# A change to a kernel

A Trainium2 kernel in raw Bass. Each change is traced through the code before it is run; then its result is given, and at the end why.

## The inputs

From the reference program:

~~~python
kernel_name = 'mk_macaron_d1_jaxref_r8_5d2a1e'
~~~

The reference program's inputs, by name, type and shape:

~~~text
L0_attn_x: float32 [1, 1024, 256]
L0_attn_Wq: float32 [256, 2048]
L0_attn_Wk: float32 [256, 2048]
L0_attn_Wv: float32 [256, 2048]
L0_attn_Wproj: float32 [2048, 256]
L0_attn_q_rms_w: float32 [128]
L0_attn_k_rms_w: float32 [128]
L0_attn_subln_w: float32 [128]
L0_ffn_gate_w: float32 [8, 256]
L0_ffn_gate_b: float32 [8]
L0_ffn_w1: bfloat16 [8, 176, 256]
L0_ffn_w2: bfloat16 [8, 256, 176]
L0_ffn_w3: bfloat16 [8, 176, 256]
L0_ffn_sw1: bfloat16 [176, 256]
L0_ffn_sw2: bfloat16 [256, 176]
L0_ffn_sw3: bfloat16 [176, 256]
~~~

## The kernel

This version passes the check below.

~~~python
from contextlib import ExitStack
import numpy as np
import concourse.bass as bass
from concourse import mybir
F32 = mybir.dt.float32
F32R = mybir.dt.float32r
BF16 = mybir.dt.bfloat16
ALU = mybir.AluOpType
ACT = mybir.ActivationFunctionType
AX_X = mybir.AxisListType.X
P = 128
EPS = 1e-5
MASKED = 1e30
LN_FLOOR = 60
BANK = 512
def need(engine, semaphore, count):
    if not isinstance(count, int) or count > 0:
        engine.wait_ge(semaphore, count)
def macaron_kernel(nc, x_in, w_qkv, w_proj, q_w, k_w, y_w, gate_w, gate_b, w_up_a, w_up_b, w_down, out):
    T, C = x_in.shape
    H = w_qkv.shape[0]
    D = P
    E = gate_w.shape[1]
    J = w_down.shape[0]
    INTER = J // (E + 1)
    TB = T // P
    CC = C // P
    JT = -(-J // P)
    JPAD = JT * P
    JTAIL = J - (JT - 1) * P
    HB = TB // 2
    HT = T // 2
    assert (T, C, D) == (1024, 256, 128) and HT == BANK
    SLOPE = [2.0 ** (-8.0 / H * (h + 1)) for h in range(2)]
    SLOPE_STEP = 2.0 ** (-8.0 / H * 2)
    QSCALE = -float(D) ** -0.5
    CHUNKS = [[(c, min(4, t + 1 - c)) for c in range(0, t + 1, 4)] for t in range(TB)]
    FIRST = [sum(len(CHUNKS[u]) for u in range(t)) for t in range(TB)]
    NCH = sum(len(c) for c in CHUNKS)
    with ExitStack() as ctx:
        def sb(name, shape, dt=F32):
            return ctx.enter_context(nc.sbuf_tensor(name, shape, dt))
        def sem(name):
            return ctx.enter_context(nc.semaphore(name))
        x = sb("x", [P, TB, C])
        xT_hi = sb("xT_hi", [P, CC, T], F32R)
        xT_lo = sb("xT_lo", [P, CC, T], F32R)
        ident = sb("ident", [P, P])
        ROW_AT = [18, 12, 15, 8, 0, 15, 8, 0]
        srow = sb("srow", [P, 21 * P])
        xn = srow[:, 0:TB * C].rearrange("p (b c) -> p b c", c=C)
        stage_a = srow[:, 0:TB * C].bitcast(BF16)[:, 0:CC * J].rearrange("p (c j) -> p c j", c=CC)
        PAIR_AT = [8, 0, 8, 0]
        pT_hi = sb("pT_hi", [P, 14, 2 * P], F32R)
        pT_lo = sb("pT_lo", [P, 14, 2 * P], F32R)
        qkv = sb("qkv", [P, TB, 3 * D])
        sq = sb("sq", [P, HB, 2 * D])
        qT_hi = sb("qT_hi", [P, 2, T], F32R)
        qT_lo = sb("qT_lo", [P, 2, T], F32R)
        kT = sb("kT", [P, 2, 2, T], F32R)
        kT_hi, kT_lo = kT[:, 0, :, :], kT[:, 1, :, :]
        v_hi = sb("v_hi", [P, 2, TB, D], F32R)
        v_lo = sb("v_lo", [P, 2, TB, D], F32R)
        raw = sb("raw", [P, 2 * (CC * 3 * D + C)])
        wraw = raw[:, 0:2 * CC * 3 * D].rearrange("p (a c d) -> p a c d", a=2, c=CC)
        wpraw = raw[:, 2 * CC * 3 * D:].rearrange("p (a c) -> p a c", a=2)
        stage_d = raw[:, :].bitcast(BF16)[:, 0:JT * C].rearrange("p (t c) -> p t c", t=JT)
        w_hi = sb("w_hi", [P, CC, 3 * D], F32R)
        w_lo = sb("w_lo", [P, CC, 3 * D], F32R)
        wp_hi = sb("wp_hi", [P, C], F32R)
        wp_lo = sb("wp_lo", [P, C], F32R)
        alibi = sb("alibi", [P, 2, T])
        stage_b = alibi[:, :, :].rearrange("p a t -> p (a t)").bitcast(BF16)[:, 0:CC * J].rearrange(
            "p (c j) -> p c j", c=CC)
        yT_hi = sb("yT_hi", [P, T], F32R)
        yT_lo = sb("yT_lo", [P, T], F32R)
        ysq = sb("ysq", [P, T])
        up_a = sb("up_a", [P, CC, JPAD], F32R)
        up_b = sb("up_b", [P, CC, JPAD], F32R)
        down = kT[:, :, :, :].rearrange("p a b t -> p (a b t)")[:, 0:JT * C].rearrange("p (t c) -> p t c", t=JT)
        expert_of = sb("expert_of", [P, JPAD], F32R)
        cwT = qT_hi[:, 0, :]
        gt, eq = (ysq[:, k * TB * E * E:(k + 1) * TB * E * E].rearrange("p (b f) -> p b f", f=E) for k in range(2))
        flat = qkv[:, :, :].rearrange("p b d -> p (b d)")
        ff_s = flat[:, 0:2 * BANK].rearrange("p (r t) -> p r t", r=2)
        ff_m = flat[:, 2 * BANK:4 * BANK].rearrange("p (r t) -> p r t", r=2)
        ff_h = flat[:, 4 * BANK:6 * BANK].rearrange("p (r t) -> p r t", r=2)
        HRING = 3
        hT_hi, hT_lo = (t[:, 0:2 * HRING, :].rearrange("p a t -> p (a t)").rearrange("p (r t) -> p r t", t=BANK)
                        for t in (pT_hi, pT_lo))
        cw_rows = sq[:, :, :].rearrange("p a (r e) -> p (a r) e", e=P)
        expert_f = ysq
        bn = sb("bn", [P, TB, 6])
        mv = sb("mv", [P, TB, 2])
        lnv = sb("lnv", [P, TB])
        rstd = sb("rstd", [P, TB])
        qk_ss = sb("qk_ss", [P, 2, HB * 2])
        qk_ln = sb("qk_ln", [P, 2, HB * 2])
        qk_r = sb("qk_r", [P, 2, HB * 2])
        y_e = sb("y_e", [P, TB])
        y_t = sb("y_t", [P, TB])
        y_ln = sb("y_ln", [P, TB])
        y_f = sb("y_f", [P, TB])
        ones = sb("ones", [P, 1])
        neg_max = sb("neg_max", [P, 2, TB])
        row_sum = sb("row_sum", [P, 2, TB])
        q_w_sb = sb("q_w_sb", [P, 1])
        q_scale = sb("q_scale", [P, 1])
        k_scale = sb("k_scale", [P, 1])
        y_scale = sb("y_scale", [P, 1])
        epst = sb("epst", [P, 1])
        slope_step = sb("slope_step", [P, 1])
        carrier = sb("carrier", [P, 1])
        gw = sb("gw", [P, CC, E])
        gw2 = sb("gw2", [P, CC, 2 * E], F32R)
        gb = sb("gb", [P, TB * E])
        lower = sb("lower", [P, E, E])
        R = {n: sb("r_" + n, [P, TB * E]) for n in
             ("z", "a", "u", "w", "lw", "d", "i", "rd", "v", "sp", "L", "mn", "s", "b")}
        R |= {"rank": R["d"], "cw": R["w"]}
        ps = ctx.enter_context(nc.psum_tensor("ps", [P, 8, BANK], F32))
        PT_BANK, M_BANK = 2, 4
        Y_BANK = (7, 6)
        X_BANK = (6, 7)
        A_BANK, B_BANK, G_BANK, ACC_BANK = 0, 2, 4, 6
        scores = ps[:, 0:2, :].rearrange("p a t -> p (a t)")
        y_sums = ps[:, X_BANK[0], 0:TB]
        s_x = [sem(f"s_x{i}") for i in range(2)]
        s_small = sem("s_small")
        s_in_a, s_in_b, s_in_d = sem("s_in_a"), sem("s_in_b"), sem("s_in_d")
        s_w = [sem(f"s_w{i}") for i in range(2)]
        s_wp = [sem(f"s_wp{i}") for i in range(2)]
        s_expert = sem("s_expert")
        s_out = sem("s_out")
        s_zeroed, s_const = sem("s_zeroed"), sem("s_const")
        s_cwzero, s_cwone = sem("s_cwzero"), sem("s_cwone")
        s_escratch, s_eof, s_dist, s_cast_d = sem("s_escratch"), sem("s_eof"), sem("s_dist"), sem("s_cast_d")
        s_alibi = sem("s_alibi")
        s_sq, s_qkn = sem("s_sq"), sem("s_qkn")
        s_wlo, s_wplo = sem("s_wlo"), sem("s_wplo")
        s_cast_a = sem("s_cast_a")
        s_lnv, s_rstd, s_xThi = sem("s_lnv"), sem("s_rstd"), sem("s_xThi")
        s_rt_act, s_cwhi = sem("s_rt_act"), sem("s_cwhi")
        s_silu, s_hhi = sem("s_silu"), sem("s_hhi")
        s_exp, s_pthi, s_row = sem("s_exp"), sem("s_pthi"), sem("s_row")
        s_qkln, s_qkr, s_xhi, s_vhi = sem("s_qkln"), sem("s_qkr"), sem("s_xhi"), sem("s_vhi")
        s_yhi, s_ysq, s_yln, s_yf = sem("s_yhi"), sem("s_ysq"), sem("s_yln"), sem("s_yf")
        s_whi, s_wphi = sem("s_whi"), sem("s_wphi")
        s_cast_b, s_gw, s_qs = sem("s_cast_b"), sem("s_gw"), sem("s_qs")
        s_bn, s_mv, s_xn, s_xTlo = sem("s_bn"), sem("s_mv"), sem("s_xn"), sem("s_xTlo")
        s_rt_dve, s_cwT = sem("s_rt_dve"), sem("s_cwT")
        s_m, s_h, s_hlo, s_acc = sem("s_m"), sem("s_h"), sem("s_hlo"), sem("s_acc")
        s_ttr, s_ptlo, s_qkss, s_xlo = sem("s_ttr"), sem("s_ptlo"), sem("s_qkss"), sem("s_xlo")
        s_ylo, s_ye, s_yt, s_vlo, s_pjadd = sem("s_ylo"), sem("s_ye"), sem("s_yt"), sem("s_vlo"), sem("s_pjadd")
        s_xtr, s_logit, s_cwtr = sem("s_xtr"), sem("s_logit"), sem("s_cwtr")
        s_a, s_b, s_g, s_down = sem("s_a"), sem("s_b"), sem("s_g"), sem("s_down")
        s_scored, s_pt, s_pv, s_qkv = sem("s_scored"), sem("s_pt"), sem("s_pv"), sem("s_qkv")
        s_xt, s_pj, s_yss = sem("s_xt"), sem("s_pj"), sem("s_yss")
        RT_DVE, RT_ACT = 22, 5
        block = ctx.enter_context(nc.Block())
        KB, QB, KA, QA = range(4)
        def xuse(i, pos):
            return 2 + 4 * i + pos
        def pair_part(pT, t, b0, nb):
            at = PAIR_AT[t // 2] + b0
            return pT[:, at:at + nb, (t % 2) * P:(t % 2 + 1) * P]
        def chunk_bank(t, c, nb):
            return ps[:, PT_BANK + (FIRST[t] + c) % 2, 0:nb * P].rearrange("p (b k) -> p b k", k=P)
        def half_columns(half):
            return slice(half * HT, (half + 1) * HT)
        def run_heads(engine, body):
            for i in (-1, 0, 1):
                body(i, i // 2, i % 2)
            with engine.Fori(1, H // 2 - 1) as it:
                body(2 * it, it, 0)
                body(2 * it + 1, it, 1)
            for i in (H - 2, H - 1, H):
                body(i, i // 2, i % 2)
        def parts(i):
            if not isinstance(i, int):
                return True, True, True, True
            return 0 <= i < H, i + 1 < H, i >= 1, i + 2 < H
        @block.sync
        def _(sp):
            def load_down():
                sp.dma_start(stage_d[:, 0:JT - 1, :],
                             w_down[0:(JT - 1) * P, :].rearrange("(t p) c -> p t c", p=P)).then_inc(s_in_d, 16)
            def load_down_tail():
                sp.dma_start(stage_d[0:JTAIL, JT - 1, :], w_down[(JT - 1) * P:, :]).then_inc(s_in_d, 16)
            sp.dma_start(x[:, 0:HB, :], x_in[0:HT, :].rearrange("(b p) c -> p b c", p=P)).then_inc(s_x[0], 16)
            sp.dma_start(x[:, HB:, :], x_in[HT:, :].rearrange("(b p) c -> p b c", p=P)).then_inc(s_x[1], 16)
            for dst, src in ((gw[:, :, :], gate_w.rearrange("(c p) e -> p c e", p=P)), (gb[:, :], gate_b),
                             (q_w_sb[:, :], q_w), (k_scale[:, :], k_w), (y_scale[:, :], y_w)):
                sp.dma_start(dst, src).then_inc(s_small, 16)
            sp.dma_start(stage_b, w_up_b.rearrange("(c p) j -> p c j", p=P)).then_inc(s_in_b, 16)
            load_down()
            sp.wait_ge(s_zeroed, 3)
            load_down_tail()
            sp.wait_ge(s_xtr, 4)
            sp.dma_start(stage_a, w_up_a.rearrange("(c p) j -> p c j", p=P)).then_inc(s_in_a, 16)
            sp.wait_ge(s_eof, 2)
            sp.dma_start(expert_of[32:32 + E + 1, :].bitcast(F32), expert_of[0:E + 1, :].bitcast(F32)).then_inc(s_expert, 16)
            def load_w(n, slot):
                need(sp, s_wlo, n - 1)
                sp.dma_start(wraw[:, slot, :, :], w_qkv[n, :, :, :]).then_inc(s_w[slot], 16)
            def load_wp(n, slot):
                need(sp, s_wplo, n - 1)
                sp.dma_start(wpraw[:, slot, :], w_proj[n, :, :]).then_inc(s_wp[slot], 16)
            sp.wait_ge(s_cast_d, 1)
            for n in range(2):
                load_w(n, n)
                load_wp(n, n)
            for n in (2, 3):
                load_w(n, n % 2)
            with sp.Fori(2, H // 2) as it:
                for slot in range(2):
                    load_w(2 * it + slot, slot)
                    load_wp(2 * it + slot - 2, slot)
            for n in (H - 2, H - 1):
                load_wp(n, n % 2)
            sp.wait_ge(s_zeroed, 4)
            load_down()
            load_down_tail()
            for half in range(2):
                sp.wait_ge(s_acc, 2 * 3 + 2 * half)
                sp.dma_start(out[half * HT:(half + 1) * HT, :].rearrange("(b p) c -> p b c", p=P),
                             x[:, half * HB:(half + 1) * HB, :]).then_inc(s_out, 16)
            sp.wait_ge(s_out, 32)
        @block.gpsimd
        def _(pool):
            pool.memset(ident[:, :], 0.0).then_inc(s_zeroed, 1)
            pool.wait_ge(s_zeroed, 1)
            pool.affine_select(out=ident[:, :], in_=ident[:, :], compare_op=ALU.not_equal, fill=1.0, base=0,
                               pattern=[[-1, P]], channel_multiplier=1).then_inc(s_const, 1)
            pool.memset(epst[:, :], EPS).then_inc(s_const, 1)
            pool.memset(slope_step[:, :], SLOPE_STEP)
            pool.memset(ones[:, :], 1.0)
            pool.memset(lower[:, :, :], 1.0).then_inc(s_zeroed, 1)
            pool.wait_ge(s_zeroed, 2)
            pool.affine_select(out=lower[:, :, :], in_=lower[:, :, :], compare_op=ALU.is_gt, fill=0.0, base=0,
                               pattern=[[1, E], [-1, E]], channel_multiplier=0).then_inc(s_const, 1)
            pool.memset(up_a[:, :, J:JPAD].bitcast(F32), 0.0)
            pool.memset(up_b[:, :, J:JPAD].bitcast(F32), 0.0)
            pool.memset(stage_d[:, JT - 1, :], 0.0).then_inc(s_zeroed, 1)
            def clear_combine_rows(f):
                need(pool, s_qkss, 2 * H * f)
                pool.memset(cw_rows[:, :, :], 0.0).then_inc(s_cwzero, 1)
                pool.wait_ge(s_cwzero, f + 1)
                for r in (0, 32):
                    last = pool.memset(cw_rows[:, :, r + E:r + E + 1], 1.0)
                last.then_inc(s_cwone, 1)
            clear_combine_rows(0)
            for n, lo in enumerate(range(0, JPAD, T)):
                k = min(T, JPAD - lo)
                need(pool, s_eof, n)
                pool.memset(expert_f[:, 0:k], 1.0).then_inc(s_escratch, 1)
                pool.wait_ge(s_escratch, 2 * n + 1)
                pool.affine_select(out=expert_f[:, 0:k], in_=expert_f[:, 0:k], compare_op=ALU.is_ge, fill=0.0,
                                   base=lo, pattern=[[1, k]], channel_multiplier=-INTER).then_inc(s_escratch, 1)
                pool.wait_ge(s_escratch, 2 * n + 2)
                pool.affine_select(out=expert_of[:, lo:lo + k], in_=expert_f[:, 0:k], compare_op=ALU.is_ge, fill=0.0,
                                   base=INTER - 1 - lo, pattern=[[-1, k]], channel_multiplier=INTER).then_inc(s_eof, 1)
            pool.wait_ge(s_in_d, 32)
            pool.tensor_copy(down[:, :, :], stage_d[:, :, :]).then_inc(s_cast_d, 1)
            pool.wait_ge(s_cast_b, 1)
            dist = alibi[:, 1, :]
            pool.iota(dist, pattern=[[-1, T]], base=T - P, channel_multiplier=1,
                      allow_small_or_imprecise_dtypes=True).then_inc(s_dist, 1)
            pool.wait_ge(s_dist, 1)
            pool.affine_select(out=dist, in_=dist, compare_op=ALU.is_ge, fill=MASKED, base=T - P,
                               pattern=[[-1, T]], channel_multiplier=1).then_inc(s_dist, 1)
            pool.wait_ge(s_dist, 2)
            pool.tensor_scalar(alibi[:, 0, :], dist, SLOPE[0], None, ALU.mult).then_inc(s_alibi, 1)
            pool.tensor_scalar(dist, dist, SLOPE[1], None, ALU.mult).then_inc(s_alibi, 1)
            def split_w(n, slot):
                pool.wait_ge(s_whi, n + 1)
                pool.tensor_tensor(w_lo[:, :, :], wraw[:, slot, :, :], w_hi[:, :, :].bitcast(F32), ALU.subtract)\
                    .then_inc(s_wlo, 1)
            def square_qk(n, half):
                pool.wait_ge(s_row, TB * n + HB * (half + 1))
                need(pool, s_qkss, 2 * n + half)
                qk = qkv[:, half * HB:(half + 1) * HB, 0:2 * D]
                pool.tensor_tensor(sq[:, :, :], qk, qk, ALU.mult).then_inc(s_sq, 1)
            def scale_qk(n, half):
                pool.wait_ge(s_qkr, 2 * n + half + 1)
                qk = qkv[:, half * HB:(half + 1) * HB, 0:2 * D].rearrange("p b (a d) -> p b a d", a=2)
                r = qk_r[:, half, :].rearrange("p (b a) -> p b a", a=2).unsqueeze(3).to_broadcast([P, HB, 2, D])
                pool.tensor_tensor(qk, qk, r, ALU.mult).then_inc(s_qkn, 1)
            split_w(0, 0)
            step_t = slope_step[:, :]
            def body(i, it, par):
                att, nxt, prev, after = parts(i)
                n = i + 1
                if prev and nxt:
                    pool.wait_ge(s_ttr, TB * i)
                    pool.tensor_tensor(alibi[:, 1 - par, :], alibi[:, 1 - par, :], step_t.to_broadcast([P, T]), ALU.mult)\
                        .then_inc(s_alibi, 1)
                if nxt:
                    square_qk(n, 0)
                if prev:
                    pool.wait_ge(s_wphi, i)
                    pool.tensor_tensor(wp_lo[:, :], wpraw[:, 1 - par, :], wp_hi[:, :].bitcast(F32), ALU.subtract)\
                        .then_inc(s_wplo, 1)
                if nxt:
                    scale_qk(n, 0)
                    square_qk(n, 1)
                    scale_qk(n, 1)
                if after:
                    split_w(i + 2, par)
            run_heads(pool, body)
            pool.wait_ge(s_wlo, H)
            pool.wait_ge(s_wplo, H)
            pool.memset(stage_d[:, JT - 1, :], 0.0).then_inc(s_zeroed, 1)
            clear_combine_rows(1)
            pool.wait_ge(s_scored, TB * H)
            pool.wait_ge(s_in_d, 64)
            pool.tensor_copy(down[:, :, :], stage_d[:, :, :]).then_inc(s_cast_d, 1)
        @block.scalar
        def _(act):
            def layer_norm(k):
                act.wait_ge(s_mv, k + 1)
                act.activation(lnv[:, :], mv[:, :, 1], ACT.Ln, bias=epst[:, :]).then_inc(s_lnv, 1)
                act.wait_ge(s_lnv, k + 1)
                act.activation(rstd[:, :], lnv[:, :], ACT.Exp, scale=-0.5).then_inc(s_rstd, 1)
                for half in range(2):
                    for c in range(CC):
                        act.wait_ge(s_xtr, 4 * k + 2 * half + c + 1)
                        act.activation(xT_hi[:, c, half * HT:(half + 1) * HT], ps[:, 2 * half + c, :], ACT.Copy)\
                            .then_inc(s_xThi, 1)
            def ffn(f):
                base = RT_DVE * f
                for n, (name, src, func, scale, after_dve) in enumerate((
                        ("a", "z", ACT.Abs, 1.0, 2), ("u", "a", ACT.Exp, -1.0, 2), ("lw", "w", ACT.Ln, 1.0, 3),
                        ("L", "sp", ACT.Ln, 1.0, 12), ("s", "L", ACT.Exp, 0.5, 14))):
                    act.wait_ge(s_rt_dve, base + after_dve)
                    if n == 1:
                        act.wait_ge(s_rt_act, RT_ACT * f + 1)
                    act.activation(R[name][:, :], R[src][:, :], func, scale=scale).then_inc(s_rt_act, 1)
                act.preload_act_table_set("silu_and_others")
                act.wait_ge(s_cwtr, f + 1)
                act.activation(cwT[:, :], ps[:, G_BANK:G_BANK + 2, :].rearrange("p a t -> p (a t)"), ACT.Copy)\
                    .then_inc(s_cwhi, 1)
                def hi(g):
                    act.wait_ge(s_h, g + 1)
                    need(act, s_down, g - HRING + 1)
                    act.activation(hT_hi[:, g % HRING, :], ff_h[:, g % 2, :], ACT.Copy).then_inc(s_hhi, 1)
                for u in range(2 * JT):
                    g = 2 * JT * f + u
                    act.wait_ge(s_a, g + 1)
                    need(act, s_m, g - 1)
                    act.activation(ff_s[:, g % 2, :], ps[:, A_BANK + g % 2, :], ACT.Silu).then_inc(s_silu, 1)
                    if u:
                        hi(g - 1)
                hi(2 * JT * (f + 1) - 1)
            act.preload_act_table_set("natural_log_exp_and_others")
            layer_norm(0)
            act.wait_ge(s_in_a, 16)
            act.activation(up_a[:, :, 0:J], stage_a, ACT.Copy).then_inc(s_cast_a, 1)
            ffn(0)
            act.preload_act_table_set("natural_log_exp_and_others")
            layer_norm(1)
            def split_w(n, slot, use):
                act.wait_ge(s_w[slot], 16 * (use + 1))
                need(act, s_qkv, TB * n)
                act.activation(w_hi[:, :, :], wraw[:, slot, :, :], ACT.Copy).then_inc(s_whi, 1)
            def exp(i, par, t):
                act.wait_ge(s_ttr, TB * i + t + 1)
                row = srow[:, P * ROW_AT[t]:P * (ROW_AT[t] + t + 1)]
                act.activation(row, row, ACT.Exp, bias=neg_max[:, par, t:t + 1], scale=-1.0,
                               accum_out=row_sum[:, par, t:t + 1]).then_inc(s_exp, 1)
            def qkv_row(n, tb):
                act.wait_ge(s_qkv, TB * n + tb + 1)
                if tb == 0:
                    need(act, s_vlo, n)
                act.activation(qkv[:, tb, :], ps[:, M_BANK + tb % 2, 0:3 * D], ACT.Copy).then_inc(s_row, 1)
            def pt_hi(i, t):
                for c, (b0, nb) in enumerate(CHUNKS[t]):
                    ch = NCH * i + FIRST[t] + c
                    act.wait_ge(s_pt, ch + 1)
                    act.activation(pair_part(pT_hi, t, b0, nb), chunk_bank(t, c, nb), ACT.Copy).then_inc(s_pthi, 1)
            def x_hi(use, half, dst, scale):
                act.wait_ge(s_xt, use + 1)
                act.activation(dst, ps[:, X_BANK[half], :], ACT.Copy, scale=scale[:, :]).then_inc(s_xhi, 1)
            def half_of(tile, par, half):
                return tile[:, par, half * HT:(half + 1) * HT]
            def qk_rsqrt(n, half):
                act.wait_ge(s_qkss, 2 * n + half + 1)
                act.activation(qk_ln[:, half, :], qk_ss[:, half, :], ACT.Ln, scale=1.0 / D, bias=epst[:, :])\
                    .then_inc(s_qkln, 1)
                act.wait_ge(s_qkln, 2 * n + half + 1)
                act.activation(qk_r[:, half, :], qk_ln[:, half, :], ACT.Exp, scale=-0.5).then_inc(s_qkr, 1)
            def y_hi(h, half):
                act.wait_ge(s_pv, 2 * h + half + 1)
                need(act, s_pj, 4 * (h - 1) + 2 * half + 2)
                act.activation(yT_hi[:, half_columns(half)], ps[:, Y_BANK[half], :], ACT.Copy, scale=y_scale[:, :])\
                    .then_inc(s_yhi, 1)
                need(act, s_yss, h)
                act.activation(ysq[:, half_columns(half)], ps[:, Y_BANK[half], :], ACT.Square).then_inc(s_ysq, 1)
            def y_rsqrt(h):
                act.wait_ge(s_yt, h + 1)
                act.activation(y_ln[:, :], y_t[:, :], ACT.Ln).then_inc(s_yln, 1)
                act.wait_ge(s_yln, h + 1)
                act.activation(y_f[:, :], y_ln[:, :], ACT.Exp, scale=-0.5).then_inc(s_yf, 1)
            split_w(0, 0, 0)
            act.wait_ge(s_qs, 1)
            def body(i, it, par):
                att, nxt, prev, after = parts(i)
                n = i + 1
                for t in range(TB):
                    if att:
                        pt_hi(i, t)
                    if att and t < 2:
                        dst, pos, scale = ((kT_hi, KB, k_scale), (qT_hi, QB, q_scale))[t]
                        x_hi(xuse(i, pos), 1, half_of(dst, par, 1), scale)
                    if nxt and t < HB:
                        qkv_row(n, 2 * t)
                        qkv_row(n, 2 * t + 1)
                    if att and t < TB - 2:
                        exp(i, par, t + 2)
                    if nxt and t >= TB - 2:
                        exp(n, 1 - par, t - (TB - 2))
                    if prev and t == 1:
                        wp_use = it - 1 + (par + 1) // 2
                        act.wait_ge(s_wp[1 - par], 16 * (wp_use + 1))
                        need(act, s_pj, 4 * (i - 1))
                        act.activation(wp_hi[:, :], wpraw[:, 1 - par, :], ACT.Copy).then_inc(s_wphi, 1)
                    if prev and t == 2:
                        y_hi(i - 1, 1)
                    if prev and t == 3:
                        y_rsqrt(i - 1)
                    if nxt and t == 3:
                        qk_rsqrt(n, 0)
                    if nxt and t == 4:
                        act.activation(v_hi[:, 1 - par, :, :], qkv[:, :, 2 * D:3 * D], ACT.Copy).then_inc(s_vhi, 1)
                        x_hi(xuse(i, KA), 0, half_of(kT_hi, 1 - par, 0), k_scale)
                    if nxt and t == 5:
                        qk_rsqrt(n, 1)
                        x_hi(xuse(i, QA), 0, half_of(qT_hi, 1 - par, 0), q_scale)
                    if after and t == 5:
                        split_w(i + 2, par, it + 1)
                    if att and t == 6:
                        y_hi(i, 0)
            run_heads(act, body)
            layer_norm(2)
            ffn(1)
        @block.vector
        def _(dve):
            dve.wait_ge(s_const, 3)
            dve.wait_ge(s_small, 80)
            dve.tensor_copy(gw2[:, :, 0:E], gw[:, :, :]).then_inc(s_gw, 1)
            dve.tensor_scalar(q_scale[:, :], q_w_sb[:, :], QSCALE, None, ALU.mult).then_inc(s_qs, 1)
            dve.wait_ge(s_gw, 1)
            dve.tensor_tensor(gw2[:, :, E:2 * E], gw[:, :, :], gw2[:, :, 0:E].bitcast(F32), ALU.subtract)\
                .then_inc(s_gw, 1)
            def layer_norm(k):
                for tb in range(TB):
                    if k == 0 and tb % HB == 0:
                        dve.wait_ge(s_x[tb // HB], 16)
                    last = dve.bn_stats(bn[:, tb, :], x[:, tb, :])
                last.then_inc(s_bn, 1)
                dve.wait_ge(s_bn, k + 1)
                for tb in range(TB):
                    last = dve.bn_aggr(mv[:, tb, :], bn[:, tb, :])
                last.then_inc(s_mv, 1)
                dve.wait_ge(s_rstd, k + 1)
                for tb in range(TB):
                    dve.tensor_scalar(xn[:, tb, :], x[:, tb, :], mv[:, tb, 0:1], rstd[:, tb:tb + 1],
                                      ALU.subtract, ALU.mult).then_inc(s_xn, 1)
                for half in range(2):
                    for c in range(CC):
                        dve.wait_ge(s_xThi, 4 * k + 2 * half + c + 1)
                        dst = (slice(None), c, slice(half * HT, (half + 1) * HT))
                        dve.tensor_tensor(xT_lo[dst], ps[:, 2 * half + c, :], xT_hi[dst].bitcast(F32), ALU.subtract)\
                            .then_inc(s_xTlo, 1)
            def ffn(f):
                steps = [RT_DVE * f]
                def step(instruction, wait=True):
                    instruction.then_inc(s_rt_dve, 1)
                    steps[0] += 1
                    if wait:
                        dve.wait_ge(s_rt_dve, steps[0])
                def after_act(n):
                    dve.wait_ge(s_rt_act, RT_ACT * f + n)
                r = {name: tile[:, :] for name, tile in R.items()}
                logits = ps[:, G_BANK, 0:TB * 2 * E].rearrange("p (b e) -> p b e", b=TB)
                by_block = R["v"][:, :].rearrange("p (b e) -> p b e", b=TB)
                dve.wait_ge(s_logit, f + 1)
                step(dve.tensor_copy(by_block, logits[:, :, E:2 * E]))
                step(dve.tensor_tensor(R["z"][:, :].rearrange("p (b e) -> p b e", b=TB), logits[:, :, 0:E],
                                       by_block, ALU.add))
                after_act(2)
                step(dve.tensor_scalar(r["w"], r["u"], 1.0, None, ALU.add))
                step(dve.tensor_scalar(r["d"], r["w"], -1.0, None, ALU.add))
                step(dve.tensor_scalar(r["i"], r["d"], 0.0, None, ALU.is_equal))
                step(dve.tensor_tensor(r["d"], r["d"], r["i"], ALU.add))
                step(dve.reciprocal(r["rd"], r["d"]))
                after_act(3)
                step(dve.tensor_tensor(r["lw"], r["lw"], r["i"], ALU.add))
                step(dve.tensor_tensor(r["v"], r["u"], r["lw"], ALU.mult))
                step(dve.tensor_tensor(r["v"], r["v"], r["rd"], ALU.mult))
                step(dve.scalar_tensor_tensor(r["sp"], r["z"], 0.0, r["v"], ALU.max, ALU.add))
                step(dve.tensor_scalar(r["sp"], r["sp"], 2.0 ** -LN_FLOOR, None, ALU.max))
                step(dve.tensor_scalar(r["mn"], r["z"], LN_FLOOR * float(np.log(2.0)), 0.0, ALU.add, ALU.min))
                after_act(4)
                step(dve.tensor_tensor(r["L"], r["L"], r["mn"], ALU.add))
                after_act(5)
                step(dve.tensor_tensor(r["b"], r["s"], gb[:, :], ALU.add))
                b = R["b"][:, :].rearrange("p (b e) -> p b e", b=TB)
                other = b.unsqueeze(2).to_broadcast([P, TB, E, E])
                own = b.unsqueeze(3).to_broadcast([P, TB, E, E])
                gt4, eq4 = (t[:, :, :].rearrange("p (b e) f -> p b e f", b=TB) for t in (gt, eq))
                dve.wait_ge(s_eof, 2)
                step(dve.tensor_tensor(gt4, other, own, ALU.is_gt), wait=False)
                step(dve.tensor_tensor(eq4, other, own, ALU.is_equal))
                first = lower[:, :, :].rearrange("p e f -> p (e f)").unsqueeze(1).to_broadcast([P, TB, E * E])
                eq3 = eq[:, :, :].rearrange("p (b e) f -> p b (e f)", b=TB)
                step(dve.tensor_tensor(eq3, eq3, first, ALU.mult))
                step(dve.tensor_tensor(gt[:, :, :], gt[:, :, :], eq[:, :, :], ALU.add))
                step(dve.tensor_reduce(r["rank"], gt[:, :, :], AX_X, ALU.add))
                step(dve.scalar_tensor_tensor(r["cw"], r["rank"], 2.0, r["s"], ALU.is_lt, ALU.mult))
                dve.wait_ge(s_cwone, f + 1)
                cw = R["cw"][:, :].rearrange("p (b e) -> p b e", b=TB)
                dve.tensor_copy(cw_rows[:, :, 0:E], cw)
                step(dve.tensor_copy(cw_rows[:, :, 32:32 + E], cw), wait=False)
                assert steps[0] == RT_DVE * (f + 1)
                dve.wait_ge(s_cwhi, f + 1)
                low = cwT[32:64, :]
                dve.tensor_tensor(low, ps[32:64, G_BANK:G_BANK + 2, :].rearrange("p a t -> p (a t)"),
                                  low.bitcast(F32), ALU.subtract).then_inc(s_cwT, 1)
                def lo(g):
                    dve.wait_ge(s_hhi, g + 1)
                    dve.tensor_tensor(hT_lo[:, g % HRING, :], ff_h[:, g % 2, :],
                                      hT_hi[:, g % HRING, :].bitcast(F32), ALU.subtract).then_inc(s_hlo, 1)
                def add_half(half):
                    dve.wait_ge(s_down, 2 * JT * f + JT * (half + 1))
                    for k in range(2):
                        rows = x[:, half * HB + 2 * k:half * HB + 2 * k + 2, :].rearrange("p b c -> p (b c)")
                        dve.scalar_tensor_tensor(rows, ps[:, ACC_BANK + k, :], 0.5, rows, ALU.mult, ALU.add)\
                            .then_inc(s_acc, 1)
                for u in range(2 * JT):
                    g = 2 * JT * f + u
                    dve.wait_ge(s_silu, g + 1)
                    dve.wait_ge(s_b, g + 1)
                    need(dve, s_h, g - 1)
                    dve.tensor_tensor(ff_m[:, g % 2, :], ps[:, B_BANK + g % 2, :], ff_s[:, g % 2, :], ALU.mult)\
                        .then_inc(s_m, 1)
                    dve.wait_ge(s_m, g + 1)
                    dve.wait_ge(s_g, g + 1)
                    need(dve, s_hlo, g - 1)
                    dve.tensor_tensor(ff_h[:, g % 2, :], ps[:, G_BANK + g % 2, :], ff_m[:, g % 2, :], ALU.mult)\
                        .then_inc(s_h, 1)
                    if u:
                        lo(g - 1)
                    if u == JT + 1:
                        add_half(0)
                lo(2 * JT * (f + 1) - 1)
                add_half(1)
            layer_norm(0)
            dve.wait_ge(s_in_b, 16)
            dve.tensor_copy(up_b[:, :, 0:J], stage_b).then_inc(s_cast_b, 1)
            ffn(0)
            dve.wait_ge(s_acc, 4)
            layer_norm(1)
            def bias_and_min(i, par, t):
                dve.wait_ge(s_scored, TB * i + t + 1)
                if t == 0:
                    dve.wait_ge(s_alibi, i + 1)
                u = t - 3
                need(dve, s_pt, NCH * i + FIRST[u] + len(CHUNKS[u]) if u >= 0
                     else NCH * (i - 1) + FIRST[TB + u] + len(CHUNKS[TB + u]))
                dve.memset(carrier[:, :], 0.0)
                k = P * (t + 1)
                dve.tensor_tensor_reduce(out=srow[:, P * ROW_AT[t]:P * ROW_AT[t] + k], in0=scores[:, 0:k], in1=alibi[:, par, T - k:T],
                                         scale=1.0, scalar=3e38, op0=ALU.add, op1=ALU.min,
                                         accum_out=neg_max[:, par, t:t + 1]).then_inc(s_ttr, 1)
            def pt_lo(i, t):
                for c, (b0, nb) in enumerate(CHUNKS[t]):
                    ch = NCH * i + FIRST[t] + c
                    dve.wait_ge(s_pthi, ch + 1)
                    dve.tensor_tensor(pair_part(pT_lo, t, b0, nb), chunk_bank(t, c, nb),
                                      pair_part(pT_hi, t, b0, nb).bitcast(F32), ALU.subtract).then_inc(s_ptlo, 1)
            def x_lo(use, half, dst, hi, scale):
                dve.wait_ge(s_xhi, use + 1)
                dve.scalar_tensor_tensor(dst, ps[:, X_BANK[half], :], scale[:, :], hi.bitcast(F32), ALU.mult, ALU.subtract)\
                    .then_inc(s_xlo, 1)
            def half_of(tile, par, half):
                return tile[:, par, half * HT:(half + 1) * HT]
            def qk_sum(n, half):
                dve.wait_ge(s_sq, 2 * n + half + 1)
                dve.tensor_reduce(qk_ss[:, half, :], sq[:, :, :].rearrange("p b (a d) -> p (b a) d", a=2), AX_X,
                                  ALU.add).then_inc(s_qkss, 1)
            def y_lo(h, half):
                dve.wait_ge(s_yhi, 2 * h + half + 1)
                dve.wait_ge(s_ysq, 2 * h + half + 1)
                dst = (slice(None), half_columns(half))
                dve.scalar_tensor_tensor(yT_lo[dst], ps[:, Y_BANK[half], :], y_scale[:, :], yT_hi[dst].bitcast(F32),
                                         ALU.mult, ALU.subtract).then_inc(s_ylo, 1)
            def y_norm(h, par):
                sums = row_sum[:, par, :]
                dve.scalar_tensor_tensor(y_e[:, :], sums, EPS, sums, ALU.mult, ALU.mult).then_inc(s_ye, 1)
                dve.wait_ge(s_yss, h + 1)
                dve.wait_ge(s_ye, h + 1)
                dve.scalar_tensor_tensor(y_t[:, :], y_sums, 1.0 / D, y_e[:, :],
                                         ALU.mult, ALU.add).then_inc(s_yt, 1)
            def add_projection(h, u):
                dve.wait_ge(s_pj, 4 * h + u + 1)
                if u == 0:
                    dve.wait_ge(s_yf, h + 1)
                for k in range(2):
                    rows = x[:, 2 * u + k, :]
                    last = dve.scalar_tensor_tensor(rows, ps[:, M_BANK + u % 2, k * C:(k + 1) * C],
                                                    y_f[:, 2 * u + k:2 * u + k + 1], rows, ALU.mult, ALU.add)
                last.then_inc(s_pjadd, 1)
            def body(i, it, par):
                att, nxt, prev, after = parts(i)
                n = i + 1
                for t in range(TB):
                    if att:
                        pt_lo(i, t)
                    if att and t < 2:
                        lo, hi, pos, scale = ((kT_lo, kT_hi, KB, k_scale), (qT_lo, qT_hi, QB, q_scale))[t]
                        x_lo(xuse(i, pos), 1, half_of(lo, par, 1), half_of(hi, par, 1), scale)
                    if att and t < TB - 2:
                        bias_and_min(i, par, t + 2)
                    if nxt and t >= TB - 2:
                        bias_and_min(n, 1 - par, t - (TB - 2))
                    if prev and t == 2:
                        y_lo(i - 1, 1)
                    if nxt and t == 2:
                        qk_sum(n, 0)
                    if prev and t == 3:
                        y_norm(i - 1, 1 - par)
                    if nxt and t == 4:
                        dve.wait_ge(s_vhi, n + 1)
                        dve.tensor_tensor(v_lo[:, 1 - par, :, :], qkv[:, :, 2 * D:3 * D],
                                          v_hi[:, 1 - par, :, :].bitcast(F32), ALU.subtract).then_inc(s_vlo, 1)
                        x_lo(xuse(i, KA), 0, half_of(kT_lo, 1 - par, 0), half_of(kT_hi, 1 - par, 0), k_scale)
                        qk_sum(n, 1)
                    if nxt and t == 5:
                        x_lo(xuse(i, QA), 0, half_of(qT_lo, 1 - par, 0), half_of(qT_hi, 1 - par, 0), q_scale)
                    if att and t == 6:
                        y_lo(i, 0)
                    if prev and t >= HB:
                        add_projection(i - 1, t - HB)
            run_heads(dve, body)
            dve.wait_ge(s_pjadd, 4 * H)
            layer_norm(2)
            ffn(1)
        @block.tensor
        def _(pe):
            pe.wait_ge(s_const, 3)
            def layer_norm(k):
                for half in range(2):
                    pe.wait_ge(s_xn, TB * k + HB * (half + 1))
                    for c in range(CC):
                        for b in range(HB):
                            last = pe.transpose(ps[:, 2 * half + c, b * P:(b + 1) * P],
                                                xn[:, half * HB + b, c * P:(c + 1) * P], ident[:, :])
                        last.then_inc(s_xtr, 1)
            def ffn(f):
                pe.wait_ge(s_xTlo, 4 * (f * 2 + 1))
                pe.wait_ge(s_gw, 2)
                for tb in range(TB):
                    for n, (c, part) in enumerate((c, part) for c in range(CC) for part in (xT_hi, xT_lo)):
                        last = pe.matmul(ps[:, G_BANK, tb * 2 * E:(tb + 1) * 2 * E], part[:, c, tb * P:(tb + 1) * P],
                                         gw2[:, c, :], start=n == 0, stop=n == 3)
                last.then_inc(s_logit, 1)
                def product(bank, weights, jt, half):
                    for n, (c, part) in enumerate((c, part) for c in range(CC) for part in (xT_hi, xT_lo)):
                        last = pe.matmul(ps[:, bank, :], weights[:, c, jt * P:(jt + 1) * P],
                                         part[:, c, half * HT:(half + 1) * HT], start=n == 0, stop=n == 3)
                    return last
                def combine_rows():
                    pe.wait_ge(s_rt_dve, RT_DVE * (f + 1))
                    for tb in range(TB):
                        last = pe.transpose(ps[:, G_BANK + tb // HB, (tb % HB) * P:(tb % HB + 1) * P],
                                            cw_rows[:, tb, :], ident[:, :])
                    last.then_inc(s_cwtr, 1)
                    pe.wait_ge(s_expert, 16)
                    pe.wait_ge(s_cwT, f + 1)
                def up(g, half, jt):
                    if g == 0:
                        pe.wait_ge(s_cast_a, 1)
                        pe.wait_ge(s_cast_b, 1)
                    need(pe, s_silu, g - 1)
                    product(A_BANK + g % 2, up_a, jt, half).then_inc(s_a, 1)
                    need(pe, s_m, g - 1)
                    product(B_BANK + g % 2, up_b, jt, half).then_inc(s_b, 1)
                def spread(g, half, jt):
                    need(pe, s_h, g - 1)
                    pe.matmul(ps[:, G_BANK + g % 2, :], expert_of[:, jt * P:(jt + 1) * P],
                              cwT[:, half * HT:(half + 1) * HT], start=True, stop=True).then_inc(s_g, 1)
                def back(g, half, jt):
                    if jt == 0 and half == 0:
                        pe.wait_ge(s_cast_d, f + 1)
                    if jt == 0:
                        need(pe, s_acc, 2 * (2 * f + half))
                    pe.wait_ge(s_hlo, g + 1)
                    for b in range(HB):
                        for part in (hT_hi, hT_lo):
                            last = pe.matmul(ps[:, ACC_BANK + b // 2, (b % 2) * C:(b % 2 + 1) * C],
                                             part[:, g % HRING, b * P:(b + 1) * P], down[:, jt, :],
                                             start=jt == 0 and part is hT_hi and b % 2 == 0,
                                             stop=jt == JT - 1 and part is hT_lo, skip_group_check=True)
                    last.then_inc(s_down, 1)
                units = [(2 * JT * f + JT * half + jt, half, jt) for half in range(2) for jt in range(JT)]
                for n, unit in enumerate(units):
                    up(*unit)
                    if n == 1:
                        combine_rows()
                        spread(*units[0])
                    if n:
                        spread(*unit)
                    if n >= 2:
                        back(*units[n - 2])
                back(*units[-2])
                back(*units[-1])
            layer_norm(0)
            ffn(0)
            layer_norm(1)
            pe.wait_ge(s_xTlo, 8)
            def score(i, par, t):
                if t == 0:
                    pe.wait_ge(s_xlo, xuse(i - 1, QA) + 1)
                if t == HB:
                    pe.wait_ge(s_xlo, xuse(i, QB) + 1)
                need(pe, s_ttr, TB * i + t)
                q = slice(t * P, (t + 1) * P)
                for c0 in range(0, t + 1, 4):
                    k = slice(c0 * P, min(t + 1, c0 + 4) * P)
                    for n, (a, b) in enumerate(((qT_hi, kT_hi), (qT_hi, kT_lo), (qT_lo, kT_hi))):
                        last = pe.matmul(scores[:, k], a[:, par, q], b[:, par, k], start=n == 0, stop=n == 2)
                last.then_inc(s_scored, 1)
            def project_qkv(n, tb):
                if tb == 0:
                    pe.wait_ge(s_wlo, n + 1)
                if tb < 2:
                    need(pe, s_pjadd, 4 * (n - 2) - 1 + tb)
                else:
                    need(pe, s_row, TB * n + tb - 1)
                last_of = 3 * CC - 1
                m = 0
                for c in range(CC):
                    for a, b in ((xT_hi, w_hi), (xT_hi, w_lo), (xT_lo, w_hi)):
                        last = pe.matmul(ps[:, M_BANK + tb % 2, 0:3 * D], a[:, c, tb * P:(tb + 1) * P], b[:, c, :],
                                         start=m == 0, stop=m == last_of)
                        m += 1
                last.then_inc(s_qkv, 1)
            def transpose_p(i, t):
                pe.wait_ge(s_exp, TB * i + t + 1)
                for c, (b0, nb) in enumerate(CHUNKS[t]):
                    need(pe, s_ptlo, NCH * i + FIRST[t] + c - 1)
                    for b in range(nb):
                        last = pe.transpose(ps[:, PT_BANK + (FIRST[t] + c) % 2, b * P:(b + 1) * P],
                                            srow[:, (ROW_AT[t] + b0 + b) * P:(ROW_AT[t] + b0 + b + 1) * P],
                                            ident[:, :])
                    last.then_inc(s_pt, 1)
            def values(i, par, u, part, has_next=True):
                if part == 0:
                    if u == 0:
                        pe.wait_ge(s_vlo, i + 1)
                        pe.wait_ge(s_xlo, xuse(i, QB) + 1)
                    if u == 2:
                        pe.wait_ge(s_xlo, xuse(i, QA) + 1 if has_next else xuse(i, QB) + 1)
                        need(pe, s_yt, i)
                    t = 2 * u + 1
                    pe.wait_ge(s_ptlo, NCH * i + FIRST[t] + len(CHUNKS[t]))
                blocks = 2 * u + 2
                for s in range(part * (u + 1), (part + 1) * (u + 1)):
                    first = P if s == blocks - 1 else 0
                    out_ = ps[:, Y_BANK[u // 2], (u % 2) * 2 * P + first:(u % 2 + 1) * 2 * P]
                    for m, (a, b) in enumerate(((v_hi, pT_hi), (v_hi, pT_lo), (v_lo, pT_hi))):
                        last = pe.matmul(out_, a[:, par, s, :], b[:, PAIR_AT[u] + s, first:],
                                         start=s == 0 and m == 0, stop=s == blocks - 1 and m == 2,
                                         skip_group_check=True)
                if u % 2 and part:
                    last.then_inc(s_pv, 1)
            def sum_squares(h):
                pe.wait_ge(s_ylo, 2 * (h + 1))
                for b in range(TB):
                    last = pe.matmul(y_sums[:, b:b + 1], ysq[:, b * P:(b + 1) * P], ones[:, :],
                                     start=True, stop=True)
                last.then_inc(s_yss, 1)
            def transpose_half(use, half, ready, count, blocks):
                pe.wait_ge(ready, count)
                need(pe, s_xlo, use)
                for b, block_ in enumerate(blocks):
                    last = pe.transpose(ps[:, X_BANK[half], b * P:(b + 1) * P], block_, ident[:, :])
                last.then_inc(s_xt, 1)
            def qk_blocks(half, which):
                return [qkv[:, half * HB + b, which * D:(which + 1) * D] for b in range(HB)]
            def project_y(h, q, rows):
                if q == 0:
                    pe.wait_ge(s_wplo, h + 1)
                if q < 2:
                    need(pe, s_row, rows + q)
                else:
                    need(pe, s_pjadd, 4 * h + q - 1)
                for k in range(2):
                    b = 2 * q + k
                    for m, (a, w) in enumerate(((yT_hi, wp_hi), (yT_hi, wp_lo), (yT_lo, wp_hi))):
                        last = pe.matmul(ps[:, M_BANK + q % 2, k * C:(k + 1) * C], a[:, b * P:(b + 1) * P], w[:, :],
                                         start=m == 0, stop=m == 2)
                last.then_inc(s_pj, 1)
            def body(i, it, par):
                att, nxt, prev, after = parts(i)
                n = i + 1
                for t in range(TB):
                    if att:
                        transpose_p(i, t)
                    if att and t < 2:
                        if t == 0:
                            need(pe, s_ylo, 2 * (i - 1) + 1)
                        transpose_half(xuse(i, (KB, QB)[t]), 1, s_qkn, 2 * i + 2, qk_blocks(1, 1 - t))
                    if att and t < TB - 2:
                        score(i, par, t + 2)
                    if nxt and t < HB:
                        project_qkv(n, 2 * t)
                    if prev and t < 2:
                        values(i - 1, 1 - par, 3, t)
                    if att and t > 1:
                        values(i, par, (t - 2) // 2, t % 2, nxt)
                    if nxt and t < HB:
                        project_qkv(n, 2 * t + 1)
                    if nxt and t >= TB - 2:
                        score(n, 1 - par, t - (TB - 2))
                    if prev and t == 3:
                        sum_squares(i - 1)
                    if nxt and t in (4, 5):
                        if prev and t == 4:
                            pe.wait_ge(s_yt, i)
                        transpose_half(xuse(i, (KA, QA)[t - 4]), 0, s_qkn, 2 * n + 1, qk_blocks(0, 5 - t))
                    if prev and t >= HB:
                        project_y(i - 1, t - HB, TB * n + 7 if nxt else TB * H - 1)
            run_heads(pe, body)
            layer_norm(2)
            ffn(1)
def kernel(**inputs):
    import concourse.bacc as bacc
    from concourse.bass_utils import run_bass_kernel_spmd
    g = {k.removeprefix("L0_"): np.asarray(v) for k, v in inputs.items()}
    x = g["attn_x"]
    _, T, C = x.shape
    H, D = 16, P
    E = g["ffn_gate_w"].shape[0]
    def heads(w):
        return w.reshape(C // P, P, H, D).transpose(2, 1, 0, 3)
    def columns(w, shared):
        return np.concatenate([w.reshape(-1, C), shared], axis=0).T
    arrays = {
        "x_in": x.reshape(T, C),
        "w_qkv": np.concatenate([heads(g["attn_Wq"]), heads(g["attn_Wk"]), heads(g["attn_Wv"])], axis=3),
        "w_proj": g["attn_Wproj"].reshape(H, D, C),
        "q_w": g["attn_q_rms_w"].reshape(D, 1),
        "k_w": g["attn_k_rms_w"].reshape(D, 1),
        "y_w": g["attn_subln_w"].reshape(D, 1),
        "gate_w": g["ffn_gate_w"].T,
        "gate_b": np.tile(g["ffn_gate_b"], (P, T // P)),
        "w_up_a": columns(g["ffn_w1"], g["ffn_sw1"]),
        "w_up_b": columns(g["ffn_w3"], g["ffn_sw3"]),
        "w_down": np.concatenate([g["ffn_w2"].transpose(0, 2, 1).reshape(-1, C), g["ffn_sw2"].T], axis=0),
    }
    arrays = {k: np.ascontiguousarray(v) for k, v in arrays.items()}
    nc = bacc.Bacc("TRN2", target_bir_lowering=False, num_devices=1)
    aps = [nc.dram_tensor(k, v.shape, mybir.dt.from_np(v.dtype), kind="ExternalInput").ap() for k, v in arrays.items()]
    out = nc.dram_tensor("out", (T, C), F32, kind="ExternalOutput").ap()
    macaron_kernel(nc, *aps, out)
    result = run_bass_kernel_spmd(nc, [arrays], core_ids=[0])
    return result.results[0]["out"].reshape(x.shape)
~~~

## The check

Each version is built for the chip and then run in the instruction-level simulator with its race detector on. The run must end, and the outputs must be finite and agree with the reference within bounds. A version can fail by a data race, a semaphore race, a deadlock, NaN or inf, wrong values, a read of memory that it has not written, or a refusal by the build. The simulator fills memory that was never written with NaN and refuses most reads of bytes that still belong to an earlier tile. The race detector takes semaphore waits and drains, with what follows from them, as order. Queue order serves between TensorE's matmuls and transposes, except in the row-tile case below; on another engine it does not order a compute instruction's write after an earlier compute instruction's read, whatever the distance. It also counts as data races, when nothing orders them, two engines on one PSUM bank and 32-partition quadrant, reads included; two matmuls from different row tiles of one tiling mode into one bank and quadrant; and two Pool instructions in which different Q7 cores both read or both write the same 16 partitions, the cores being counted from each operand's start partition. A wait on an engine's compute instruction covers its earlier compute instructions. Most reads of SBUF or PSUM bytes last written under another tensor's name are refused, padding included.

## Change 1, to the kernel above

~~~diff
--- before.py
+++ after.py
@@ -412,6 +412,9 @@
                     if att and t < 2:
                         dst, pos, scale = ((kT_hi, KB, k_scale), (qT_hi, QB, q_scale))[t]
                         x_hi(xuse(i, pos), 1, half_of(dst, par, 1), scale)
+                    if nxt and t in (4, 5):
+                        dst, pos, scale = ((kT_hi, KA, k_scale), (qT_hi, QA, q_scale))[t - 4]
+                        x_hi(xuse(i, pos), 0, half_of(dst, 1 - par, 0), scale)
                     if nxt and t < HB:
                         qkv_row(n, 2 * t)
                         qkv_row(n, 2 * t + 1)
@@ -428,14 +431,12 @@
                         y_hi(i - 1, 1)
                     if prev and t == 3:
                         y_rsqrt(i - 1)
-                    if nxt and t == 3:
+                    if nxt and t == 2:
                         qk_rsqrt(n, 0)
                     if nxt and t == 4:
+                        act.wait_ge(s_row, TB * (n + 1))
                         act.activation(v_hi[:, 1 - par, :, :], qkv[:, :, 2 * D:3 * D], ACT.Copy).then_inc(s_vhi, 1)
-                        x_hi(xuse(i, KA), 0, half_of(kT_hi, 1 - par, 0), k_scale)
-                    if nxt and t == 5:
                         qk_rsqrt(n, 1)
-                        x_hi(xuse(i, QA), 0, half_of(qT_hi, 1 - par, 0), q_scale)
                     if after and t == 5:
                         split_w(i + 2, par, it + 1)
                     if att and t == 6:
@@ -620,6 +621,9 @@
                     if att and t < 2:
                         lo, hi, pos, scale = ((kT_lo, kT_hi, KB, k_scale), (qT_lo, qT_hi, QB, q_scale))[t]
                         x_lo(xuse(i, pos), 1, half_of(lo, par, 1), half_of(hi, par, 1), scale)
+                    if nxt and t in (4, 5):
+                        lo, hi, pos, scale = ((kT_lo, kT_hi, KA, k_scale), (qT_lo, qT_hi, QA, q_scale))[t - 4]
+                        x_lo(xuse(i, pos), 0, half_of(lo, 1 - par, 0), half_of(hi, 1 - par, 0), scale)
                     if att and t < TB - 2:
                         bias_and_min(i, par, t + 2)
                     if nxt and t >= TB - 2:
@@ -634,10 +638,7 @@
                         dve.wait_ge(s_vhi, n + 1)
                         dve.tensor_tensor(v_lo[:, 1 - par, :, :], qkv[:, :, 2 * D:3 * D],
                                           v_hi[:, 1 - par, :, :].bitcast(F32), ALU.subtract).then_inc(s_vlo, 1)
-                        x_lo(xuse(i, KA), 0, half_of(kT_lo, 1 - par, 0), half_of(kT_hi, 1 - par, 0), k_scale)
                         qk_sum(n, 1)
-                    if nxt and t == 5:
-                        x_lo(xuse(i, QA), 0, half_of(qT_lo, 1 - par, 0), half_of(qT_hi, 1 - par, 0), q_scale)
                     if att and t == 6:
                         y_lo(i, 0)
                     if prev and t >= HB:
@@ -812,6 +813,10 @@
                         if t == 0:
                             need(pe, s_ylo, 2 * (i - 1) + 1)
                         transpose_half(xuse(i, (KB, QB)[t]), 1, s_qkn, 2 * i + 2, qk_blocks(1, 1 - t))
+                    if nxt and t == 4:
+                        if prev:
+                            pe.wait_ge(s_yt, i)
+                        transpose_half(xuse(i, KA), 0, s_qkn, 2 * n + 1, qk_blocks(0, 1))
                     if att and t < TB - 2:
                         score(i, par, t + 2)
                     if nxt and t < HB:
@@ -826,10 +831,8 @@
                         score(n, 1 - par, t - (TB - 2))
                     if prev and t == 3:
                         sum_squares(i - 1)
-                    if nxt and t in (4, 5):
-                        if prev and t == 4:
-                            pe.wait_ge(s_yt, i)
-                        transpose_half(xuse(i, (KA, QA)[t - 4]), 0, s_qkn, 2 * n + 1, qk_blocks(0, 5 - t))
+                    if nxt and t == 4:
+                        transpose_half(xuse(i, QA), 0, s_qkn, 2 * n + 1, qk_blocks(0, 0))
                     if prev and t >= HB:
                         project_y(i - 1, t - HB, TB * n + 7 if nxt else TB * H - 1)
             run_heads(pe, body)
~~~

### Trace

1. Hunks in order.
   - ACT, early in each `t`: `x_hi` for KA at t=4 and QA at t=5 now follows `pt_hi`. It touches bank 6, `kT_hi`/`qT_hi` slot 1-par half 0, `s_xt` and `s_xhi`.
   - ACT, late: `qk_rsqrt(n, 0)` moves from t=3 to t=2. At t=4 a wait on `s_row` is added, and `qk_rsqrt(n, 1)` comes in from t=5. The old `x_hi` calls leave.
   - DVE: `x_lo` for KA and QA moves to just after `pt_lo` at t=4 and 5. The old calls leave; `qk_sum(n, 1)` stays at t=4.
   - PE: the KA transpose, with its `s_yt` wait, moves ahead of `score` at t=4. The QA transpose moves from t=5 to late t=4, before `project_y`. Bank 6, `qkv` rows 0-3, `s_qkn`, `s_xlo`, `s_xt`.

2. Counts and block choice. `xuse(i, KA)` is 4i+4 and `xuse(i, QA)` is 4i+5. For i=-1 these are 0 and 1; for i=0, KB=2, QB=3, KA=4, QA=5; for i=14, KA=60 and QA=61. Each engine still issues KB, QB, KA, QA, so `s_xt`, `s_xhi` and `s_xlo` keep their meaning. The old `5 - t` gave 1 at t=4 and 0 at t=5; the new `qk_blocks(0, 1)` for KA and `qk_blocks(0, 0)` for QA select K then Q. The scales, `k_scale` then `q_scale`, match. At i=15 `nxt` is false and nothing is issued.

3. Can `qk_rsqrt(n, 0)` at t=2 hang ACT? It waits `s_qkss` 2n+1, which comes from DVE's `qk_sum(n, 0)` at t=2.
   - For i=-1: ACT copies rows 0-3 at t=0,1, so `s_row` reaches 4 and Pool's `square_qk(0, 0)` runs. `s_sq`=1, DVE sums, and `s_qkss`=1 releases ACT.
   - For a middle trip, i=4, n=5: DVE first does `pt_lo(4,2)` (ACT's `pt_hi` is earlier), `bias_and_min(4, 4)`, and `y_lo(3, 1)`. The score for row 4 comes from PE at t=2, after `transpose_p(4,2)`, whose exp was issued at ACT t=0. It also needs `s_xlo` for QB from t=1. `y_lo(3, 1)` needs `y_hi(3, 1)`, which stands before `qk_rsqrt` in ACT's t=2.
   - Pool reaches `square_qk(5, 0)` after the alibi multiply, which waits `s_ttr` 32 (all of head 3), and then waits `s_row` 44, reached at ACT t=1.
   
   No link needs a later ACT instruction, so the chain ends.

4. Can the early KA transpose hang PE? It waits `s_yt` i, `s_qkn` 2n+1 and `s_xlo` 4i+4. `s_yt` comes from `y_norm(i-1)` at DVE t=3, fed by `sum_squares(i-1)` at PE t=3, earlier on the PE queue. `s_qkn` comes from Pool's `scale_qk(n, 0)` after `s_qkr` 2n+1, now set at ACT t=2. Pool's `wp_lo` step between needs `s_wphi` i from ACT t=1. `s_xlo` 4i+4 is QB's `x_lo` at DVE t=1. All lie behind; PE proceeds to `score(i, par, 6)`.

5. t=4 on ACT and DVE together.
   - ACT: `pt_hi(i,4)`, `x_hi` KA, `exp(i,6)`, the `s_row` wait, `v_hi`, `qk_rsqrt(n,1)`.
   - DVE: `pt_lo(i,4)`, `x_lo` KA, `bias_and_min(i,6)`, `v_lo`, `qk_sum(n,1)`, `add_projection(i-1,0)`.
   
   `exp(i,6)` needs the DVE minimum of row 6, which needs PE's score issued after KA's transpose. `v_lo` needs `v_hi`. `qk_rsqrt(n,1)` needs `qk_sum(n,1)`, which needs Pool's `square_qk(n,1)`: that waits `s_row` 8n+8 (ACT t=3) and follows `scale_qk(n,0)`. Every arrow points backwards in both queues.
   
   PE at the end of t=4 stops in `need(pe, s_xlo, use)` with 4i+5 for QA; DVE's KA `x_lo` is second in its t=4 list and depends only on ACT's second item. PE then runs `project_y(i-1,0)`, which feeds `add_projection` after `qk_sum`. No cycle.

6. t=5: ACT's `x_hi` QA waits `s_xt` 4i+6, already issued at PE t=4. DVE's `x_lo` QA follows. At t=6 `values` with u=2 waits `xuse(i, QA) + 1` and `score(n, 1 - par, 0)` waits the same; both are met at DVE t=5.

7. Bank 6 between engines. Its users in body i are `values(i-1, ., 3)` at t=0,1, the ACT reads in `y_hi(i-1,1)`, the DVE read in `y_lo(i-1,1)`, `y_sums`, and then KA and QA. `y_lo` waits both `s_yhi` and `s_ysq`, so `sum_squares` follows all those reads. `y_norm` reads `y_sums` and increments `s_yt`, and the moved `pe.wait_ge(s_yt, i)` stands before KA's transpose. KA's ACT read precedes its DVE read by `s_xhi`, and QA's transposes wait KA's `s_xlo`. `values` at t=4,5 has u=1, so `Y_BANK[0]` is bank 7: no overlap. For i=0 there is no previous y, and `s_xlo` 4 covers QA of i=-1. For i=-1, banks 6 and 7 were emptied by `add_half`, and PE had waited `s_xTlo` 8, which follows it on DVE.

8. What did the removed t=3 `qk_rsqrt` cover? Its wait on `s_qkln` followed rows 6 and 7 on ACT, so it ordered those writes before `v_hi` read them. The Trainium skill's VectorE page shows a same-engine read after write going stale without a wait, and also names a ScalarE accumulator output read as the next operand. Now `qk_rsqrt` at t=2 covers only rows 0-5. The added `act.wait_ge(s_row, TB * (n + 1))` asks for 8 at n=0 and 128 at n=15, exactly after row 7. It also covers `v_lo` through `s_vhi`. ACT reaches it after issuing all eight rows, so it cannot hang.

9. Reuse of small tiles. `qk_r[:, 0]` is rewritten for n+1 after `s_qkss` 2n+3, which follows Pool's square for n+1, later on Pool than `scale_qk(n, 0)`. `qk_ln` half 0 is rewritten behind the same chain, and that chain passed `s_qkr` of head n. `sq` is rewritten by `square_qk(n, 1)` only after `s_qkss` 2n+1. `qk_ss` halves are separate. All ordered.

10. Reuse of large tiles. `kT`/`qT` slot 1-par belonged to head i-1, whose scores ended in the previous body; `x_hi` waits a later PE transpose, so those reads are done. `v_hi` slot 1-par was last read by `values(i-1, ., 3)` at t=0,1; ACT now passes the KA `s_xt` wait first, which comes later on PE. `v_lo` follows through `s_vhi`. `qkv` rows 0-3 are overwritten by `qkv_row(n+1, 0)` to `qkv_row(n+1, 3)` only after `s_qkv` from PE in the next body, later than QA's transposes. V columns 256-383 stay apart from the Pool scaling of columns 0-255.

11. Operands keep their forms: ACT Copy with a `[P,1]` scale from PSUM, and DVE with one PSUM tensor input and SBUF inputs starting at partition 0. Names `dst, pos, scale` and `lo, hi` are bound before each use. The new `s_row` count is an expression in the loop variable, like its neighbours.

12. Weighing. No cycle, unordered access or wrong count was found. The riskiest access is `v_hi` reading rows 6 and 7 of `qkv` after the covering wait moved away; the line `act.wait_ge(s_row, TB * (n + 1))` closes it. Second is KA's earlier write into bank 6, closed by the moved `s_yt` wait. The forecast is that the version passes.

Verdict before the run: it passes the check (chance of passing: 90 in 100).

### Result

The version passed the check.

## Why change 1 passed

A near version failed with a data race:

~~~text
RaceCondition: Single-core race (core 0)
READ(qkv) without proper synchronization with prior op WRITE(qkv) which is Activation instruction #81, but this READ is only synchronized with Activation instructions through #80.
Prior Instruction I-531 : ACT Activation wait:S[s_qkv]>=7 out=[dt.float32@qkv_set+2304:[[3072, 128], [1, 384]]] in=[dt.float32@ps_set+2048:[[4096, 128], [1, 384]], 0, 1, 0] func=ActivationFunctionType.Copy  update:S[s_row]++1
Current Instruction I-536 : ACT Activation out=[dt.float32r@v_hi_set:[[2048, 128], [1, 1024]]] in=[dt.float32@qkv_set+256:[[3072, 128], [384, 8], [1, 128]], 0, 1, 0] func=ActivationFunctionType.Copy  update:S[s_vhi]++1
~~~

From that version to this one:

~~~diff
--- before.py
+++ after.py
@@ -435,4 +435,5 @@
                         qk_rsqrt(n, 0)
                     if nxt and t == 4:
+                        act.wait_ge(s_row, TB * (n + 1))
                         act.activation(v_hi[:, 1 - par, :, :], qkv[:, :, 2 * D:3 * D], ACT.Copy).then_inc(s_vhi, 1)
                         qk_rsqrt(n, 1)
~~~

The change moves `qk_rsqrt(n, 0)` from t=3 to t=2. In its old place, after `qkv_row(n, 6)` and `qkv_row(n, 7)`, its waits on `s_qkln` made ACT wait for its own later instruction, which covered the earlier row copies before `v_hi` read all eight rows of `qkv`. At t=2 those waits cover only rows 0 to 5. Rows 6 and 7 are copied at t=3 and `v_hi` reads them at t=4.

The line that keeps this right is `act.wait_ge(s_row, TB * (n + 1))`: for n=0 it asks for 8, the count after the eighth row.

The near version lacks only that line. Its message names I-531, the ACT copy with `wait:S[s_qkv]>=7` into `qkv_set+2304`. One row of `qkv` is 384 elements, so 2304 = 6 × 384 is row 6. The reader, I-536, is the `v_hi` copy over eight rows, "only synchronized with Activation instructions through #80", while the write is #81.

The rule comes from the message and the stated check: issue order on ACT does not order a read after a write. The VectorE skill page measures stale same-engine reads on DVE, and for a ScalarE accumulator output used as the next op's `scale`.

On a chip. No chip run of this version is shown, and a pass in the simulator leaves that open.

The trace in hindsight. The forecast was right, and step 8 decided it: it found the cover lost with the moved `qk_rsqrt`, and the added `s_row` wait that replaces it, with 8 at n=0 and 128 at n=15. Step 7 rightly closed the early write into bank 6 with the moved `s_yt` wait. In step 10, "`kT`/`qT` slot 1-par belonged to head i-1, whose scores ended in the previous body" holds, because row 7 of head i-1 is scored at t=5 there. The counts recomputed in steps 2 to 6 agree with the code. The pass settles, for the simulator, the doubts about a cycle in steps 3 to 5. Step 7's list of the users of bank 6 in body i is incomplete: `values` with u=2 at t=6,7 also writes `Y_BANK[1]`, which is bank 6, and the wait on `xuse(i, QA) + 1` named in step 6 orders that write after the QA reads. The other steps hold.

To carry over. When an ACT instruction with a self-wait is moved earlier in a raw Bass loop, check which later same-engine reads relied on that wait for writes issued in between, and that a new wait's count reaches the last of those writes.
